# A change to a kernel

A Trainium2 kernel in raw Bass. Each change is traced through the code before it is run; then its result is given, and at the end why.

## The inputs

From the reference program:

~~~python
kernel_name = 'mk_seq_preln_d1_jaxref_r4_11a00e'
~~~

The reference program's inputs, by name, type and shape:

~~~text
L0_attn_x: float32 [2, 2048, 1024]
L0_attn_Wq_d: float32 [1024, 12]
L0_attn_bq_d: float32 [12]
L0_attn_W_qk: float32 [12, 128]
L0_attn_b_qk: float32 [128]
L0_attn_Wkv_d: float32 [1024, 4]
L0_attn_bkv_d: float32 [4]
L0_attn_Wv_u: float32 [4, 1024]
L0_attn_bv_u: float32 [1024]
L0_attn_Wo: float32 [1024, 1024]
L0_attn_bo: float32 [1024]
L0_ffn_lora_A: float32 [8, 16, 1024]
L0_ffn_lora_B: float32 [8, 1024, 16]
L0_ffn_W: float32 [1024, 1024]
L0_ffn_bias: float32 [1024]
L0_ffn_lora_weights: float32 [8]
~~~

## The kernel

This version passes the check below. Parts that the changes do not touch are left out, as marked.

~~~python
from contextlib import ExitStack
import concourse.bass as bass
from concourse import mybir
F32 = mybir.dt.float32
F32R = mybir.dt.float32r
BF16 = mybir.dt.bfloat16
I32 = mybir.dt.int32
ALU = mybir.AluOpType
ACT = mybir.ActivationFunctionType
AX = mybir.AxisListType
P = 128
N = 512
def build_block(nc, x, wq_d, bq_d, w_qk, b_qk, wkv_d, bkv_d, wv_u, bv_u, wo, bo,
                lora_a, lora_b, w_ffn, bias_ffn, lora_w, out):
    B, S, D = x.shape
    QL = wq_d.shape[1]
    L = wkv_d.shape[1]
    H = w_qk.shape[1] // L
# ... lines 19 to 22 left out
    SCALE = L ** -0.5
    BOUND_LIMIT = 30.0
    T = B * S
    CHUNKS = T // N
    CB = S // N
    TT = N // P
    KT = S // P
    KB = D // P
    G4 = H // 4
    W5 = L + 1
# ... lines 33 to 41 left out
    QROW = 16
    assert H * L == P and NL * RANK == P and D == 2 * N and HD == 32
    x_t = x.rearrange("b s d -> (b s) d").rearrange("(t p) d -> t p d", p=P)
    out_t = out.rearrange("b s d -> (b s) d").rearrange("(t p) d -> t p d", p=P)
    qd = nc.dram_tensor("q_parts", [H, KEYS, T], BF16, kind="Internal").ap()
    with ExitStack() as ctx:
        def sb(name, shape, dt):
            return ctx.enter_context(nc.sbuf_tensor(name, shape, dt))
        def sem(name):
            return ctx.enter_context(nc.semaphore(name))
        ps = ctx.enter_context(nc.psum_tensor("ps", [P, 8, N], F32))
        ident = sb("ident", [P, P], F32)
        ones = sb("ones", [P, P], F32)
        head_of_row = sb("head_of_row", [P, H], F32)
# ... lines 56 to 60 left out
        wqk_sb = sb("wqk_sb", [P, P], F32)
        bqk_sb = sb("bqk_sb", [P, 3], F32)
        sel_latent = sb("sel_latent", [P, P], F32)
# ... lines 64 to 66 left out
        shift_f = nc.alloc_sbuf_tensor_at("shift_f", [P, 2, N], F32, offset=lora_bt_at)
# ... lines 68 to 74 left out
        shift_parts = nc.alloc_sbuf_tensor_at("shift_parts", [P, PARTS, N], BF16, offset=o_t_at)
        xn_t_at = nc.sbuf_base
        xn_t = sb("xn_t", [P, 2, 2, KB, P], F32R)
        q_abs = nc.alloc_sbuf_tensor_at("q_abs", [P, CHUNKS, N], F32, offset=xn_t_at)
# ... lines 79 to 81 left out
        w_eff = nc.alloc_sbuf_tensor_at("w_eff", [P, 2, KB, D], F32R, offset=area_at)
# ... lines 83 to 85 left out
        x_turned = area[:, T + 2 * TT * D:T + 2 * TT * D + KB * N].rearrange("p (k n) -> p k n", k=KB)
        key_t = sb("key_t", [P, T], BF16)
        CW = 3 * W5
        c_wide = sb("c_wide", [P, T // P, CW + 32], F32)
# ... lines 90 to 99 stand in the diff
        o_q = sb("o_q", [P, TT, H * L], F32)
        recip = sb("recip", [P, TT, 4, 4], F32)
        y = sb("y", [P, TT, D], F32)
        xn = sb("xn", [P, TT, D], F32)
# ... lines 104 to 111 stand in the diff
        tight_f = sb("tight_f", [1, 1], F32)
        tight = sb("tight", [1, 1], I32)
        row_max = sb("row_max", [P, TT, H], F32)
        x_mv = sb("x_mv", [P, 2, TT, 2], F32)
# ... lines 116 to 122 left out
        wv_in = xn_b[0:L, 1, :]
        wkv_in = small[:, 0:KB * L].rearrange("p (k n) -> p k n", k=KB)
        wq_in = small[:, 32:32 + KB * QL].rearrange("p (k n) -> p k n", k=KB)
        coef = small[:, 136:137]
        wvbv_t = small[:, 144:144 + G4 * L + G4]
        wv_t = wvbv_t[:, 0:G4 * L].rearrange("p (g n) -> p g n", g=G4)
        bv_col = wvbv_t[:, G4 * L:G4 * L + G4]
        bias_row = small[0:1, 192:192 + P]
# ... lines 131 to 136 stand in the diff
        zero_ok = sem("zero_ok")
        wqk_zero = sem("wqk_zero")
        pool_zero = sem("pool_zero")
        bias_ps = sem("bias_ps")
        down_ok = sem("down_ok")
# ... lines 142 to 145 left out
        x_in = [[sem(f"x_in{ring}_{t}") for t in range(TT)] for ring in range(4)]
# ... lines 147 to 159 left out
        high_ready = sem("high_ready")
        q_ps = sem("q_ps")
        caug_ps = sem("caug_ps")
        caug_ready = sem("caug_ready")
# ... lines 164 to 171 left out
        bound_w_ready = sem("bound_w_ready")
        bound_ps = sem("bound_ps")
        bound_read = sem("bound_read")
# ... lines 175 to 181 stand in the diff
        m_loaded = sem("m_loaded")
        m_scores = sem("m_scores")
        m_max = sem("m_max")
# ... lines 185 to 211 left out
        last_normed = sem("last_normed")
        last_back = sem("last_back")
        last_high = sem("last_high")
# ... lines 215 to 221 stand in the diff
        BEHIND = 2
        UNITS = 2 * TT
        START = 2
        START_AT_2 = (t_moved, lat_ready, caug_ready, q_read, lat_split, caug_ps, q_ps, part_ready, spread_ps,
# ... lines 226 to 229 left out
        SHIFTS_0 = 16 * SHIFT_BLOCKS * (CB - 1)
# ... lines 231 to 251 left out
        STORE_AT = [min(-(-at // KT), G4 - 1) for at in TILE_END]
# ... lines 253 to 259 left out
        TURN_0_AT = 4 * KT + 3
        W_BEFORE = (4 * KT - W_AT) // 4
        @block.sync
        def _(sp):
            for s in START_AT_2:
                sp.sem_inc(s, START)
            for slot in range(2):
                sp.sem_inc(q_stored[slot], Q_STORES)
# ... lines 268 to 278 left out
            def store_q(c, slot):
                sp.wait_ge(q_split, c + 1)
                for i in range(BLOCKS):
                    sp.dma_start(qd[:, BLOCK_AT[i]:BLOCK_AT[i] + L, bass.ds(c * N, N)], q_parts[:, slot, QUERY_PART[i], :]).then_inc(q_stored[slot], 16)
# ... lines 283 to 296 left out
            def store_shifts(b, first, last):
                for j in range(first, last):
                    for i in range(SHIFT_BLOCKS):
                        sp.dma_start(qd[:, i * W5 + L, (b * CB + j) * N:(b * CB + j + 1) * N],
                                     shift_parts[32 * j:32 * j + H, QUERY_PART[i], :]
                                     ).then_inc(first_shift if b + j == 0 else shift_stored, 16)
            def load_q(c, g, slot, done):
                for h in range(4):
                    src = qd[bass.ds(g * 4 + h, 1), :, bass.ds(c * N, N)].rearrange("a r n -> (a r) n")
                    sp.dma_start(q_in[TILE * h:TILE * h + KEYS, slot, :], src).then_inc(done, 16)
            for c in (CHUNKS - 4, CHUNKS - 3):
                store_q(c, c % 2)
            sp.wait_ge(shift_split, 1)
# ... lines 310 to 314 left out
            store_shifts(0, 1, CB)
# ... lines 316 to 326 left out
            sp.wait_ge(shift_split, 2)
            store_shifts(1, 0, CB)
            for slot in range(2):
                sp.wait_ge(q_stored[slot], Q_STORES * (1 + CHUNKS // 2))
            sp.wait_ge(shift_stored, SHIFTS)
            sp.wait_ge(tight_ok, 1)
            with sp.If(sp.value_load(tight[:, :], min_val=0, max_val=1) < 1):
                sp.wait_ge(q_loaded[1], Q_LOADS)
                with sp.Fori(0, CHUNKS) as c:
# ... lines 336 to 340 left out
                    for i in range(SHIFT_BLOCKS):
                        sp.dma_start(qd[:, i * W5 + L, bass.ds(c * N, N)], shift_parts[0:H, QUERY_PART[i], :]).then_inc(m_stored, 16)
# ... lines 343 to 392 left out
        def _(pool):
            pool.memset(wqk_sb[:, :], 0.0).then_inc(wqk_zero, 1)
            pool.memset(bqk_sb[:, 2:3], 0.0).then_inc(wqk_zero, 1)
            pool.memset(ident[:, :], 0.0).then_inc(pool_zero, 1)
            pool.wait_ge(pool_zero, 1)
            pool.affine_select(out=ident[:, :], in_=ident[:, :], compare_op=ALU.not_equal, fill=1.0, base=0,
# ... lines 399 to 402 left out
            pool.memset(c_wide[:, :, :], 0.0).then_inc(zero_ok, 1)
            def deviations_x(c):
                slot = c % 2
                v, a, r = (x_r[:, slot, i, :] for i in range(3))
# ... lines 407 to 410 left out
                pool.tensor_scalar(v, x_mv[:, slot, :, 1], EPS, None, ALU.add).then_inc(p_r, 1)
                pool.wait_ge(p_r, n + 1)
                pool.tensor_scalar(r.bitcast(I32), v.bitcast(I32), -0.5, float(0x5F3759DF), ALU.mult, ALU.add).then_inc(p_r, 1)
                pool.wait_ge(p_r, n + 2)
                for i in range(3):
                    pool.tensor_tensor(a, r, r, ALU.mult).then_inc(p_r, 1)
                    pool.wait_ge(p_r, n + 3 + 4 * i)
                    pool.tensor_tensor(a, a, v, ALU.mult).then_inc(p_r, 1)
                    pool.wait_ge(p_r, n + 4 + 4 * i)
                    pool.tensor_scalar(a, a, -0.5, 1.5, ALU.mult, ALU.add).then_inc(p_r, 1)
                    pool.wait_ge(p_r, n + 5 + 4 * i)
                    pool.tensor_tensor(r, a, r, ALU.mult).then_inc(p_r, 1)
# ... lines 423 to 425 left out
                pool.tensor_tensor(diag[:, :, :], ident[:, :].unsqueeze(1).to_broadcast([P, TT, P]),
                                   r.unsqueeze(2).to_broadcast([P, TT, P]), ALU.mult).then_inc(diag_ready, 1)
            def split_q(c):
                slot = c % 2
                rest, parts = part_f[:, 1, :], q_parts[:, slot]
                pool.wait_ge(q_here[slot], 2 * (c // 2) + 2)
# ... lines 432 to 444 left out
            with pool.Fori(0, CHUNKS) as c:
                for t in range(TT):
                    pool.wait_ge(x_back[t], (c + 1) * 16)
                    pool.tensor_tensor(y[:, t, :], y[:, t, :], attn_bias[:, :], ALU.add).then_inc(xb_ready, 1)
                for t in range(TT):
                    pool.wait_ge(xn_ready, (CHUNKS + c) * TT + t + 1)
                    pool.wait_ge(t_ready, START + CHUNKS * KB + (c * TT + t) * 2 + 2)
                    pool.tensor_tensor(y[:, t, :], y[:, t, :], ffn_bias[:, :], ALU.add).then_inc(yb_ready, 1)
        @block.scalar
        def _(act):
# ... lines 455 to 465 stand in the diff
                act.wait_ge(down_done, c * KB + kb + 1)
                nc.scalar.activation(x_turned[:, kb, :], ps[:, kb % 4, :], ACT.Copy).then_inc(t_moved, 1)
            def move_latents(c, slot):
                act.wait_ge(lat_split, START + c - 1)
                act.wait_ge(spread_ps, START + c + 1)
                nc.scalar.activation(lat[:, slot, :], ps[:, 5, :], ACT.Identity, bias=down_bias[:, 0:1]
                                     ).then_inc(lat_ready, 1)
            def round_latents(c, slot):
                nc.scalar.activation(part_high[:, slot, :], ps[:, 5, :], ACT.Identity, bias=down_bias[:, 0:1]
                                     ).then_inc(high_ready, 1)
            def move_values(c):
                act.wait_ge(caug_ps, START + c + 1)
                nc.scalar.activation(c_wide[:, bass.ds(c * TT, TT), CW:CW + W5],
                                     ps[:, 6, :].rearrange("p (t m) -> p t m", t=TT)[:, :, 0:W5], ACT.Copy
                                     ).then_inc(caug_ready, 1)
            def move_q_abs(c):
                act.wait_ge(q_ps, START + c + 1)
                nc.scalar.activation(q_abs[:, c, :], ps[:, 7, :], ACT.Abs, bias=bqk_sb[:, 1:2], scale=SCALE).then_inc(q_read, 1)
            def move_q(c, slot, rounds):
                act.wait_ge(q_stored[slot], Q_STORES * (rounds + 1))
                act.wait_ge(q_ps, START + c + 1)
                nc.scalar.activation(q_parts[:, slot, 0, :], ps[:, 7, :], ACT.Identity, bias=bqk_sb[:, 1:2], scale=SCALE
                                     ).then_inc(q_here[slot], 1)
                nc.scalar.activation(q_f32[:, bass.ds(c * N, N)], ps[:, 7, :], ACT.Identity, bias=bqk_sb[:, 1:2], scale=SCALE
                                     ).then_inc(q_here[slot], 1)
            def move_r(c):
                act.wait_ge(r_ps, c + 1)
                act.wait_ge(part_ready, START + c)
                nc.scalar.activation(o_sb[:, :], ps[:, 5, :], ACT.Copy).then_inc(r_moved, 1)
            def move_chunk(c):
                for kb in range(KB):
                    move_turned(c, kb)
# ... lines 498 to 518 stand in the diff
                with act.Fori(0, CHUNKS) as c:
                    nc.scalar.activation(lat[:, 0, :], q_f32[:, bass.ds(c * N, N)], ACT.Abs).then_inc(m_abs, 1)
                    act.wait_ge(m_used, 1)
                    act.sem_inc(m_used, -1)
            def exps(c, first):
# ... lines 524 to 530 stand in the diff
                            act.wait_ge(pv_done, c * STEPS + step - PROBS + 1)
                        nc.scalar.activation(probs[:, (c * STEPS + step) % PROBS, bass.ts(pair, 2 * N)],
                                             ps[:, 2 * (i % SCORE_SLOTS):2 * (i % SCORE_SLOTS) + 2, :]
                                             .rearrange("p a n -> p (a n)"),
# ... lines 535 to 540 left out
            for t in range(TT):
                nc.scalar.activation(o_sb[:, bass.ts(t, P)], ps[:, SUMS, bass.ts(t, P)], ACT.Copy).then_inc(last_o, 1)
            for t in range(TT):
                act.wait_ge(last_back, t + 1)
                nc.scalar.activation(o_t[:, 0, bass.ts(t, P)], ps[:, BACK_BANK[t], 0:P], ACT.Copy).then_inc(last_high, 1)
            for t in range(TT):
                act.wait_ge(ffn_ready, START + (p * TT + max(t - 1, 0)) * 2)
                for u in range(2):
                    act.wait_ge(t_ready, START + CHUNKS * KB + (p * TT + t) * 2 + u + 1)
                    nc.scalar.activation(xn_t[:, t % 2, 0, 4 * u:4 * u + 4, :].rearrange("p a n -> p (a n)"),
                                         ps[:, 4 + u, :], ACT.Copy).then_inc(y_high, 1)
# ... lines 552 to 565 stand in the diff
                    if kb == 0:
                        pe.wait_ge(x_in[c % RING][t], 16 * (c // RING + 1))
                    last = nc.tensor.transpose(ps[:, kb % 4, bass.ts(t, P)], x_tiles[c % RING][:, t, bass.ts(kb, P)], ident[:, :])
                last.then_inc(t_ready, 1)
            def turn_first():
                for t in range(TT):
                    pe.wait_ge(x_in[0][t], 16)
                    for kb in range(4):
# ... lines 574 to 585 stand in the diff
                                            start=(four == 0), stop=(four == 1))
                last.then_inc(down_done, 4)
            def spread_r(c):
                pe.wait_ge(diag_ready, c + 1)
                pe.wait_ge(high_ready, c)
                nc.tensor.matmul(ps[:, 5, :], ones[:, :], diag[:, :, :].rearrange("p t n -> p (t n)"), start=True, stop=True
                                 ).then_inc(r_ps, 1)
            def sum_parts(c):
                pe.wait_ge(part_ready, START + c + 1)
                pe.wait_ge(r_moved, c + 1)
                nc.tensor.matmul(ps[:, 5, :], spread[:, :], down_part[:, :], start=True, stop=True).then_inc(spread_ps, 1)
# ... lines 597 to 602 stand in the diff
                    pe.wait_ge(bound_read, 1)
                for t in range(TT):
                    last = nc.tensor.transpose(ps[:, 6, bass.ts(t, P)], lat[:, slot, bass.ts(t, P)], ident[:, :])
                last.then_inc(caug_ps, 1)
# ... lines 607 to 617 stand in the diff
                pe.wait_ge(q_read, START + (b + 1) * CB)
                for j in range(CB):
                    last = nc.tensor.matmul(ps[32 * j:32 * j + H, bank, :], bound_w[:, b, :], q_abs[:, b * CB + j, :],
                                            start=True, stop=True)
                last.then_inc(bound_ps, 1)
            def stage1(c):
                for kb in range(KB):
                    if c or kb >= 4:
                        turn_x(c, kb)
                    if kb == 3 and c == 0:
                        turn_first()
# ... lines 629 to 634 stand in the diff
                    if kb == 2 and c == CHUNKS - 1:
                        pe.wait_ge(caug_ready, START + c - 1)
# ... lines 637 to 668 stand in the diff
                for b in range(B):
                    with pe.Fori(b * CB, (b + 1) * CB) as c:
                        with pe.Fori(0, G4):
                            pe.wait_ge(m_loaded, Q_LOADS)
                            pe.sem_inc(m_loaded, -Q_LOADS)
                            for u in range(4 * TT):
                                if u >= 2:
                                    pe.wait_ge(m_max, u - 1)
                                for n in range(KT // 4):
                                    last = nc.tensor.matmul(ps[:, 4 * (u % 2) + n, :],
                                                            q_in[TILE * (u // TT):TILE * (u // TT) + KEYS, 1, bass.ts(u % TT, P)],
# ... lines 680 to 687 left out
                        nc.tensor.matmul(ps[0:H, 6, :], bound_w[:, b, :], lat[:, 0, :], start=True, stop=False).then_inc(m_used, 1)
                        for t in range(TT):
                            last = nc.tensor.matmul(ps[0:H, 6, bass.ts(t, P)], row_max[:, t, :], ident[:, :],
# ... lines 691 to 696 left out
            def turn_values():
                pe.wait_ge(lora_in, LORA_IN)
                for g in range(G4):
                    nc.tensor.transpose(ps[:, SHARED, bass.ts(g, L)], wv_in[:, bass.ts(g, P)], ident[0:L, 0:L])
                nc.tensor.transpose(ps[:, SHARED, G4 * L:G4 * L + G4], bv_rows, ident[0:G4, 0:G4]).then_inc(prep_ps, 1)
            def turn_lora(m):
                free_bank(m - 1)
                for a in range(4):
                    last = nc.tensor.transpose(ps[:, SHARED, bass.ts(a, P)],
                                               lora_b_sb[:, (m - PREP_LORA) * 4 + a].rearrange("p n r -> p (n r)"), ident[:, :])
                last.then_inc(prep_ps, 1)
            def times_wo(m, weights, odd):
# ... lines 709 to 712 left out
                for g in range(odd, G4, 2):
                    i = g // 2
                    last = nc.tensor.matmul(ps[32 * i:32 * i + 32, SHARED, :], weights[:, g, :],
                                            w_stage[half][:, g // 2, bass.ts(g % 2, N)], start=(odd == 0), stop=(odd == 1))
# ... lines 717 to 722 left out
            def turn_w(k):
# ... lines 724 to 728 left out
                for a in range(4):
                    last = nc.tensor.transpose(ps[:, SHARED, bass.ts(a, P)], w_stage[half][:, a, bass.ts(kb, P)], ident[:, :])
                last.then_inc(prep_ps, 1)
            def lora_update(k):
                free_bank(PREP_W + 2 * k + 1)
                nc.tensor.matmul(ps[:, SHARED, :], lora_a_sb[:, bass.ts(k % KB, P)],
                                 lora_bt[:, bass.ts(k // KB, N)], start=True, stop=True).then_inc(prep_ps, 1)
            def prepare(g, kt):
                step = g * KT + kt
# ... lines 738 to 752 left out
            def scores(c, b, step, first):
                g, kt = divmod(step, KT)
# ... lines 755 to 757 left out
                for h in range(4):
                    at = 2 * ((i + h // 2) % SCORE_SLOTS) + h % 2
                    last = nc.tensor.matmul(ps[:, at, :], key_t[TILE * h:TILE * h + KEYS, bass.ts(b * KT + kt, P)],
# ... lines 761 to 763 left out
            def values(c, b, step):
                g, kt = divmod(step, KT)
                at = CW - W5 * (g % 4)
                pe.wait_ge(exp_done, 2 * (c * STEPS + step) + 2)
                for h in range(4):
                    last = nc.tensor.matmul(ps[32 * h:32 * h + 32, SUMS, :], c_wide[:, b * KT + kt, at:at + 32],
                                            probs[:, (c * STEPS + step) % PROBS, bass.ts(h, N)], start=(kt == 0 and g % 4 == 0),
                                            stop=(kt == KT - 1 and g % 4 == 3))
                last.then_inc(pv_done, 1)
            def turn_o(c, half):
                pe.wait_ge(o_moved, 2 * c + half + 1)
                for t in range(TT):
                    last = nc.tensor.transpose(ps[:, SHARED, bass.ts(t, P)], o_sb[:, bass.ts(t, P)], ident[:, :])
                last.then_inc(o_turned, 1)
            THREE = ((0, 0), (0, 1), (1, 0))
            def turn_back(p):
                pe.wait_ge(o_normed, (p + 1) * 2)
                for t in range(TT):
                    last = nc.tensor.transpose(ps[:, SHARED, bass.ts(t, P)], o_q[:, t, :], ident[:, :])
                last.then_inc(o_back, 1)
            def project(p, t, n, bank):
                for i, (a, b) in enumerate(THREE):
                    last = nc.tensor.matmul(ps[:, bank, :], o_t[:, a, bass.ts(t, P)], w_vo[:, b, bass.ts(n, N)],
                                            start=(i == 0), stop=(i == 2))
                last.then_inc(proj_ready, 1)
            def turn_y(p, t, u, bank):
                for a in range(4):
                    last = nc.tensor.transpose(ps[:, bank, bass.ts(a, P)], y[:, t, bass.ts(4 * u + a, P)], ident[:, :])
                last.then_inc(t_ready, 1)
            def dense(p, t, half, kb, bank):
                for i, (a, b) in enumerate(THREE):
                    last = nc.tensor.matmul(ps[:, bank, :], xn_t[:, t % 2, a, kb, :], w_eff[:, b, kb, bass.ts(half, N)],
# ... lines 796 to 799 left out
            def dense_burst(p, t, half, j):
                size = BURST[t][half]
                for kb, i in PRODUCTS[size * j:size * (j + 1)]:
                    a, b = THREE[i]
                    last = nc.tensor.matmul(ps[:, SHARED, :], xn_t[:, t % 2, a, kb, :], w_eff[:, b, kb, bass.ts(half, N)],
# ... lines 805 to 847 left out
            def attention(c, b, b_before=None):
                first = b_before is None
                for g in range(G4):
                    for kt in range(KT):
                        step = g * KT + kt
                        scores(c, b, step, first)
                        if first and step < BEHIND:
                            keep_busy(8, SHARED if step else 2 * SCORE_SLOTS - 1)
                        if kt == KT - 1 and c * G4 + g + 1 < CHUNKS * G4:
                            pe.wait_ge(q_loaded[(g + 1) % 2], ((c * G4 + g + 1) // 2 + 1) * Q_LOADS)
                        if step % 2 == 0:
# ... lines 859 to 861 left out
                            if step:
                                if first and step == BEHIND:
                                    pe.wait_ge(bound_read, 2)
                                if (step - BEHIND) % (4 * KT) == 0 and not (first and g == 0):
# ... lines 866 to 881 left out
            for c in range(1, CHUNKS):
                attention(c, c // CB, (c - 1) // CB)
            for step in range(STEPS - BEHIND, STEPS):
                values(CHUNKS - 1, B - 1, step)
# ... lines 886 to 888 left out
            for t in range(TT):
                pe.wait_ge(last_o, t + 1)
                nc.tensor.transpose(ps[:, t, 0:P], o_sb[:, bass.ts(t, P)], ident[:, :]).then_inc(last_turned, 1)
            def back_last(t):
                pe.wait_ge(last_normed, t + 1)
                nc.tensor.transpose(ps[:, BACK_BANK[t], 0:P], o_q[:, t, :], ident[:, :]).then_inc(last_back, 1)
# ... lines 895 to 931 left out
        def _(dve):
            class Chain:
                def __init__(self, s):
                    self.sem, self.n = s, 0
                def put(self, ins):
                    self.n += 1
                    ins.then_inc(self.sem, 1)
                def wait(self):
                    dve.wait_ge(self.sem, self.n)
                def then(self, ins):
                    self.put(ins)
                    self.wait()
# ... lines 944 to 946 left out
            def measure(ch, tile, t):
                for n in range(2):
                    ch.put(nc.vector.bn_stats(stats[:, t, n, :], tile[:, t, bass.ts(n, N)]))
            def deviations(ch, slot=0, tiles=range(TT)):
                ch.wait()
                for t in tiles:
                    ch.put(nc.vector.bn_aggr(mv[:, t, :], stats[:, t, :, :].rearrange("p n s -> p (n s)")))
                ch.wait()
                lo, hi = tiles[0], tiles[-1] + 1
                v, r, a = nw[:, slot, 0, lo:hi], nw[:, slot, 3, lo:hi], nw[:, slot, 1, lo:hi]
                ch.then(nc.vector.tensor_scalar(v, mv[:, lo:hi, 1], EPS, None, ALU.add))
                ch.then(nc.vector.tensor_scalar(a.bitcast(I32), v.bitcast(I32), 1, None, ALU.logical_shift_right))
                ch.then(nc.vector.tensor_scalar(r.bitcast(I32), a.bitcast(I32), -1.0, float(0x5F3759DF), ALU.mult, ALU.add))
                for _ in range(3):
                    ch.then(nc.vector.scalar_tensor_tensor(out=a, in0=r, scalar=-0.5, in1=r, op0=ALU.mult, op1=ALU.mult))
                    ch.then(nc.vector.tensor_tensor(a, a, v, ALU.mult))
                    ch.then(nc.vector.scalar_tensor_tensor(out=r, in0=a, scalar=1.5, in1=r, op0=ALU.add, op1=ALU.mult))
                ch.end()
            def centre(ch, rows, at):
                total = row_sum[:, at:at + 1]
                ch.then(nc.vector.tensor_reduce(total, rows, AX.X, ALU.add))
                ch.then(nc.vector.tensor_scalar(total, total, -1.0 / D, None, ALU.mult))
                ch.then(nc.vector.tensor_scalar(rows, rows, total, None, ALU.add))
# ... lines 970 to 976 left out
            def split_shift(rows, bank, done, largest=None, then=None, beside=None):
                ch = Chain(v_shift)
                shift, rest = shift_f[0:rows, 0, :], shift_f[0:rows, 1, :]
                parts = shift_parts[0:rows]
                if largest is not None:
                    ch.then(nc.vector.tensor_reduce(largest, ps[0:rows, bank, :], AX.X, ALU.max))
                if then:
                    then()
# ... lines 985 to 995 stand in the diff
                nc.vector.tensor_tensor(parts[:, 2, :], rest, parts[:, 1, :], ALU.subtract).then_inc(done, 1)
            def split_three_pass(high, low, bank_part, moved):
                ch = Chain(v_hi)
                ch.then(nc.vector.tensor_copy(high, bank_part))
                ch.end()
                nc.vector.tensor_tensor(low, bank_part, high.bitcast(F32), ALU.subtract).then_inc(moved, 1)
            def statistics(c):
                ch = Chain(v_ln)
                for t in range(TT):
                    dve.wait_ge(x_in[c % RING][t], 16 * (c // RING + 1))
                    measure(ch, x_tiles[c % RING], t)
                averages(ch, c)
            def averages(ch, c):
# ... lines 1009 to 1011 left out
                for t in range(TT):
                    ch.put(nc.vector.bn_aggr(x_mv[:, c % 2, t, :], stats[:, t, :, :].rearrange("p n s -> p (n s)")))
                ch.end()
                dve.sem_inc(x_measured, 1)
            def scale_parts(c):
                dve.wait_ge(spread_ps, START + c)
                dve.wait_ge(q_ps, START + c)
# ... lines 1019 to 1036 stand in the diff
                ch.then(nc.vector.tensor_copy(part_b[:, :], rest))
# ... lines 1038 to 1054 stand in the diff
            ch = Chain(v_set)
            ch.put(nc.vector.memset(bias_row, 0.0))
            ch.put(nc.vector.tensor_copy(sel_latent[:, :].rearrange("p (h d) -> p h d", d=L),
                                         ident[:, 0:L].unsqueeze(1).to_broadcast([P, H, L])))
            ch.put(nc.vector.tensor_reduce(head_of_row[:, :], ident[:, :].rearrange("p (h d) -> p h d", d=L), AX.X, ALU.add))
            for i in range(2):
                ch.put(nc.vector.tensor_reduce(less_high[:, i:i + 1], ident[:, :].rearrange("p (h r) -> p h r", r=TILE)
                                               [:, :, BLOCK_AT[KEY_PART.index(i + 1)]:KEYS], AX.XY, ALU.add))
            ch.put(nc.vector.tensor_reduce(fold[:, :], ident[:, :].rearrange("p (i m) -> p m i", m=32), AX.X, ALU.add))
            ch.wait()
            for i in range(BLOCKS):
                ch.put(nc.vector.tensor_copy(spread[:, :].rearrange("p (h r) -> p h r", r=TILE)[:, :, BLOCK_AT[i]:BLOCK_AT[i] + L],
                                             fold[:, 0:L].unsqueeze(1).to_broadcast([P, 4, L])))
# ... lines 1068 to 1071 left out
            dve.wait_ge(w_in, W_IN)
            ch.put(nc.vector.tensor_scalar(less_high[:, :], less_high[:, :], -1.0, None, ALU.mult))
            ch.put(nc.vector.tensor_copy(w_down[:, :, 0:L], wkv_in))
            for i in range(BLOCKS):
                ch.put(nc.vector.tensor_copy(bias_row.rearrange("p (h r) -> p h r", r=TILE)[:, :, BLOCK_AT[i]:BLOCK_AT[i] + L],
                                             bkv_row.unsqueeze(1).to_broadcast([1, 4, L])))
            for i in range(SHIFT_BLOCKS):
                at = W5 * i + L
                ch.put(nc.vector.memset(bias_row.rearrange("p (h r) -> p h r", r=TILE)[:, :, at:at + 1], 1.0))
            ch.put(nc.vector.tensor_copy(w_down[:, :, QROW:QROW + QL], wq_in))
            ch.wait()
            ch.end()
            dve.sem_inc(down_ok, 1)
# ... lines 1085 to 1088 left out
            dve.wait_ge(bias_ps, 1)
            nc.vector.tensor_copy(down_bias[:, :], ps[:, 7, 0:1]).then_inc(down_ok, 1)
            ch = Chain(v_set)
            ch.then(nc.vector.tensor_reduce(w_mean[:, :], ps[:, 7, 32:32 + KB * 32].rearrange("p (k n) -> p n k", n=32), AX.X, ALU.add))
# ... lines 1093 to 1121 stand in the diff
                with dve.Fori(0, CHUNKS) as c:
                    with dve.Fori(0, G4) as g:
                        for u in range(4 * TT):
                            dve.wait_ge(m_scores, u + 1)
                            nc.vector.tensor_reduce(row_max[:, u % TT, bass.ds(g * 4 + u // TT, 1)],
                                                    ps[:, 4 * (u % 2):4 * (u % 2) + KT // 4, :], AX.XY, ALU.max
# ... lines 1128 to 1131 left out
                    split_shift(H, 6, m_split)
            dve.wait_ge(shift_stored, SHIFTS)
            dve.wait_ge(prep_ps, 1)
            nc.vector.tensor_copy(wvbv_t, ps[:, SHARED, 0:G4 * L + G4]).then_inc(prep_ok, 1)
            ch = Chain(v_set)
            ch.put(nc.vector.memset(lv[:, :, :], 0.0))
            ch.put(nc.vector.memset(bv_wide[:, :, :], 0.0))
            ch.wait()
            ch.end()
            for half in range(2):
                m = PREP_LORA + half
                dve.wait_ge(prep_ps, m)
                nc.vector.tensor_scalar(lora_bt[:, bass.ts(half, N)], ps[:, SHARED, :], coef, LORA_SCALE,
                                        ALU.mult, ALU.mult).then_inc(prep_ok, 1)
            dve.wait_ge(prep_ok, 1)
            for odd in range(2):
                for h in range(4):
                    at = 16 * odd + L * h
                    nc.vector.tensor_copy(lv[32 * h:32 * h + 32, odd::2, at:at + L], wv_t[32 * h:32 * h + 32, odd::2, :])
# ... lines 1151 to 1154 left out
            for half in range(2):
                m = PREP_VO + half
                dve.wait_ge(prep_ps, m)
                split_three_pass(w_vo[:, 0, bass.ts(half, N)], w_vo[:, 1, bass.ts(half, N)], ps[:, SHARED, :], prep_ok)
# ... lines 1159 to 1162 left out
            for half in range(2):
                m = PREP_BIAS + half
                dve.wait_ge(prep_ps, m)
                nc.vector.tensor_tensor(attn_bias[:, bass.ts(half, N)], ps[:, SHARED, :], attn_bias[:, bass.ts(half, N)],
                                        ALU.add).then_inc(prep_ok, 1)
            def move_w(k):
                m, kb, cols = PREP_W + 2 * k, k % KB, bass.ts(k // KB, N)
# ... lines 1170 to 1175 left out
                ch.then(nc.vector.tensor_tensor(base, ps[:, SHARED, :], base, ALU.add))
                ch.end()
                split_three_pass(w_eff[:, 0, kb, cols], w_eff[:, 1, kb, cols], base, prep_ok)
            def move_o(c, half, first=False):
                dve.wait_ge(pv_done, (c * 2 + half + 1) * 4 * KT)
# ... lines 1181 to 1183 left out
            def norm_o(c, half):
# ... lines 1185 to 1188 left out
                nc.vector.reciprocal(recip[:, :, :, :], turned[:, :, :, :, L]).then_inc(v_rec, 1)
                dve.wait_ge(v_rec, c * 2 + half + 1)
                for t in range(TT):
                    last = nc.vector.tensor_tensor(
                        o_q[:, t, 64 * half:64 * half + 64].rearrange("p (g h d) -> p h g d", h=4, d=L),
                        turned[:, t, :, :, 0:L], recip[:, t, :, :].unsqueeze(3).to_broadcast([P, 4, 4, L]), ALU.mult)
# ... lines 1195 to 1199 left out
            def residual(p, t, banks, ch):
                dve.wait_ge(xb_ready, p * TT + t + 1)
                for n in range(2):
                    dve.wait_ge(proj_ready, START + (p * TT + t) * 2 + n + 1)
                    nc.vector.tensor_tensor(y[:, t, bass.ts(n, N)], ps[:, banks[n], :], y[:, t, bass.ts(n, N)], ALU.add
                                            ).then_inc(y_ready, 1)
                    dve.wait_ge(y_ready, START + (p * TT + t) * 2 + n + 1)
                    ch.put(nc.vector.bn_stats(stats[:, t, n, :], y[:, t, bass.ts(n, N)]))
# ... lines 1208 to 1214 left out
            def add_dense(p, t, half, bank=SHARED):
                dve.wait_ge(yb_ready, p * TT + t + 1)
                dve.wait_ge(ffn_ready, START + (p * TT + t) * 2 + half + 1)
                nc.vector.scalar_tensor_tensor(out=y[:, t, bass.ts(half, N)], in0=ps[:, bank, :], scalar=nw[:, 0, 3, t:t + 1],
                                               in1=y[:, t, bass.ts(half, N)], op0=ALU.mult, op1=ALU.add
# ... lines 1220 to 1257 left out
            def norm_last(t):
                dve.wait_ge(last_turned, t + 1)
                turned = ps[:, t, 0:P].rearrange("p (h m) -> p h m", h=4)[:, :, 0:4 * W5].rearrange("p h (g d) -> p h g d", d=W5)
                nc.vector.reciprocal(recip[:, t, :, :], turned[:, :, :, L]).then_inc(last_rec, 1)
                dve.wait_ge(last_rec, t + 1)
                nc.vector.tensor_tensor(o_q[:, t, 64:128].rearrange("p (g h d) -> p h g d", h=4, d=L),
                                        turned[:, :, :, 0:L], recip[:, t, :, :].unsqueeze(3).to_broadcast([P, 4, 4, L]),
                                        ALU.mult).then_inc(last_normed, 1)
            def split_last(t):
                dve.wait_ge(last_high, t + 1)
                nc.vector.tensor_tensor(o_t[:, 1, bass.ts(t, P)], ps[:, BACK_BANK[t], 0:P],
                                        o_t[:, 0, bass.ts(t, P)].bitcast(F32), ALU.subtract).then_inc(last_low, 1)
# ... lines 1270 to 1322 left out
~~~

## The check

Each version is built for the chip and then run in the instruction-level simulator with its race detector on. The run must end, and the outputs must be finite and agree with the reference within bounds. A version can fail by a data race, a semaphore race, a deadlock, NaN or inf, wrong values, a read of memory that it has not written, or a refusal by the build. The simulator fills memory that was never written with NaN and refuses most reads of bytes that still belong to an earlier tile. The race detector takes semaphore waits and drains, with what follows from them, as order. Queue order serves between TensorE's matmuls and transposes, except in the row-tile case below; on another engine it does not order a compute instruction's write after an earlier compute instruction's read, whatever the distance. It also counts as data races, when nothing orders them, two engines on one PSUM bank and 32-partition quadrant, reads included; two matmuls from different row tiles of one tiling mode into one bank and quadrant; and two Pool instructions in which different Q7 cores both read or both write the same 16 partitions, the cores being counted from each operand's start partition. A wait on an engine's compute instruction covers its earlier compute instructions. Most reads of SBUF or PSUM bytes last written under another tensor's name are refused, padding included.

## Change 1, to the kernel above

~~~diff
--- before.py
+++ after.py
@@ -90,10 +90,10 @@
         q_in = sb("q_in", [P, 2, N], BF16)
         probs_at = nc.sbuf_base
         probs = sb("probs", [P, PROBS, 4 * N], F32)
-        lat = nc.alloc_sbuf_tensor_at("lat", [P, 2, N], F32, offset=probs_at)
-        down_part = nc.alloc_sbuf_tensor_at("down_part", [P, N], F32, offset=probs_at + 4 * 2 * N)
-        part_b = nc.alloc_sbuf_tensor_at("part_b", [P, N], BF16, offset=probs_at + 4 * 3 * N)
-        part_high = nc.alloc_sbuf_tensor_at("part_high", [P, 2, N], BF16, offset=probs_at + 4 * 4 * N)
+        part_high = nc.alloc_sbuf_tensor_at("part_high", [P, 2, N], BF16, offset=probs_at + 4 * 7 * N)
+        lat = nc.alloc_sbuf_tensor_at("lat", [P, 2, N], F32, offset=probs_at + 4 * 8 * N)
+        down_part = nc.alloc_sbuf_tensor_at("down_part", [P, N], F32, offset=probs_at + 4 * 10 * N)
+        part_b = nc.alloc_sbuf_tensor_at("part_b", [P, N], BF16, offset=probs_at + 4 * 11 * N)
         q_parts = sb("q_parts_sb", [P, 2, PARTS, N], BF16)
         part_f = sb("part_f", [P, 2, N], F32)
         o_sb = sb("o_sb", [P, N], F32)
@@ -104,8 +104,8 @@
         stats = sb("stats", [P, TT, 2, 6], F32)
         mv = sb("mv", [P, TT, 2], F32)
         nw = sb("nw", [P, 2, 4, TT], F32)
-        c_max = sb("c_max", [P, CHUNKS], F32)
-        c_maxb = sb("c_maxb", [P, B], F32)
+        c_top = sb("c_top", [P, B, L], F32)
+        c_most = sb("c_most", [L, B], F32)
         bound_w = sb("bound_w", [P, B, H], F32)
         small = sb("small", [P, 512], F32)
         bound_max = sb("bound_max", [P, B + 1], F32)
@@ -131,6 +131,8 @@
         bkv_row = small[0:1, 320:320 + L]
         bv_rows = small[0:G4, 384:384 + P]
         w_in = sem("w_in")
+        wqk_in = sem("wqk_in")
+        query_ps = sem("query_ps")
         lora_in = sem("lora_in")
         stage_in = [sem("stage_in0"), sem("stage_in1")]
         const_ok = sem("const_ok")
@@ -175,7 +177,9 @@
         shift_split = sem("shift_split")
         first_shift = sem("first_shift")
         shift_stored = sem("shift_stored")
-        c_max_ready = sem("c_max_ready")
+        c_top_ready = sem("c_top_ready")
+        c_turned = sem("c_turned")
+        c_most_ready = sem("c_most_ready")
         min_ready = sem("min_ready")
         tight_ps = sem("tight_ps")
         tight_ok = sem("tight_ok")
@@ -215,7 +219,8 @@
         last_low = sem("last_low")
         y_high = sem("y_high")
         block = ctx.enter_context(nc.Block())
-        W_IN = 9 * 16
+        W_IN = 3 * 16
+        WQK_IN = 6 * 16
         LORA_IN = (6 + KB) * 16
         PAIRS = 2 * KT
         STEPS = G4 * KT
@@ -455,11 +460,11 @@
             act.dma_start(wkv_in, wkv_d.rearrange("(k p) n -> p k n", p=P)).then_inc(w_in, 16)
             act.dma_start(wq_in, wq_d.rearrange("(k p) n -> p k n", p=P)).then_inc(w_in, 16)
             act.dma_start(bkv_row, bkv_d.rearrange("(a n) -> a n", a=1)).then_inc(w_in, 16)
-            act.dma_start(bqk_sb[:, 0:1], b_qk.rearrange("(p a) -> p a", a=1)).then_inc(w_in, 16)
+            act.dma_start(bqk_sb[:, 0:1], b_qk.rearrange("(p a) -> p a", a=1)).then_inc(wqk_in, 16)
             act.wait_ge(wqk_zero, 2)
             for i in range(4):
-                act.dma_start(wqk_sb[32 * i + QROW:32 * i + QROW + QL, :], w_qk).then_inc(w_in, 16)
-            act.dma_start(bqk_sb[QROW:QROW + QL, 2:3], bq_d.rearrange("(p a) -> p a", a=1)).then_inc(w_in, 16)
+                act.dma_start(wqk_sb[32 * i + QROW:32 * i + QROW + QL, :], w_qk).then_inc(wqk_in, 16)
+            act.dma_start(bqk_sb[QROW:QROW + QL, 2:3], bq_d.rearrange("(p a) -> p a", a=1)).then_inc(wqk_in, 16)
             act.sem_inc(down_done, KB)
             def move_turned(c, kb):
                 act.wait_ge(t_ready, START + c * KB + kb + 1)
@@ -498,21 +503,23 @@
                     if kb == 4 and c:
                         move_latents(c - 1, (c - 1) % 2)
                         round_latents(c - 1, (c - 1) % 2)
-                    if kb == KB - 1:
+                    if kb == 1 and c == 1:
+                        move_r(0)
+                    if kb == KB - 1 and c:
                         move_r(c)
                     if kb == KB - 1 and c:
                         move_values(c - 1)
                         move_q(c - 1, (c - 1) % 2, (c - 1) // 2)
                         move_q_abs(c - 1)
             move_chunk(0)
-            act.wait_ge(down_ok, 3)
+            act.wait_ge(down_ok, 4)
             act.wait_ge(zero_ok, 1)
             for c in range(1, CHUNKS):
                 move_chunk(c)
             move_latents(CHUNKS - 1, 1)
+            move_values(CHUNKS - 1)
             move_q_abs(CHUNKS - 1)
             round_latents(CHUNKS - 1, 1)
-            move_values(CHUNKS - 1)
             move_q(CHUNKS - 1, 1, CHUNKS // 2 - 1)
             act.wait_ge(tight_ok, 1)
             with act.If(act.value_load(tight[:, :], min_val=0, max_val=1) < 1):
@@ -524,7 +531,7 @@
                 for step in range(STEPS):
                     for pair in range(2):
                         i = 2 * (c * STEPS + step) + pair
-                        if i == 0:
+                        if i == 3:
                             act.wait_ge(lat_split, START + CHUNKS)
                         act.wait_ge(s_ready, i + 1)
                         if pair == 0 and c * STEPS + step >= PROBS:
@@ -552,14 +559,21 @@
         @block.tensor
         def _(pe):
             pe.wait_ge(const_ok, 4)
+            def keep_busy(times, bank, tile=wqk_sb):
+                for _ in range(times):
+                    nc.tensor.transpose(ps[:, bank, 0:P], tile[:, :], ident[:, :])
+            WARM = (2, 6, 4)
+            keep_busy(16, 5, ident)
             def first_weights():
                 pe.wait_ge(w_in, W_IN)
                 pe.wait_ge(down_ok, 1)
                 nc.tensor.matmul(ps[:, 7, 0:1], bias_row, ones[0:1, 0:1], start=True, stop=True)
-                nc.tensor.matmul(ps[:, 7, 1:2], wqk_sb[0:32, :], bqk_sb[0:32, 2:3], start=True, stop=True)
                 last = nc.tensor.matmul(ps[:, 7, 32:32 + KB * 32], ones[:, :], w_down[:, :, :].rearrange("p k n -> p (k n)"),
                                         start=True, stop=True)
                 last.then_inc(bias_ps, 1)
+            def query_bias():
+                pe.wait_ge(wqk_in, WQK_IN)
+                nc.tensor.matmul(ps[:, 6, 0:1], wqk_sb[0:32, :], bqk_sb[0:32, 2:3], start=True, stop=True).then_inc(query_ps, 1)
             def turn_x(c, kb):
                 pe.wait_ge(t_moved, START + c * KB + kb - 3)
                 for t in range(TT):
@@ -574,12 +588,14 @@
                         last = nc.tensor.transpose(ps[:, kb, bass.ts(t, P)], x_tiles[0][:, t, bass.ts(kb, P)], ident[:, :])
                         if t == TT - 1:
                             last.then_inc(t_ready, 1)
+                    if t < TT - 1:
+                        keep_busy(WARM[t], 5, ident)
             def down(c, four):
                 pe.wait_ge(t_moved, START + c * KB + 4 * four + 4)
                 if four == 0:
                     pe.wait_ge(part_ready, START + c)
                 if c == 0 and four == 0:
-                    pe.wait_ge(down_ok, 4)
+                    pe.wait_ge(down_ok, 3)
                 for i in range(4):
                     k = 4 * four + i
                     last = nc.tensor.matmul(ps[32 * i:32 * i + 32, 4, :], w_down[:, k, :], x_turned[:, k, :],
@@ -597,6 +613,10 @@
             def turn_latents(c, slot):
                 pe.wait_ge(lat_ready, START + c + 1)
                 pe.wait_ge(caug_ready, START + c)
+                if c == 0:
+                    pe.wait_ge(down_ok, 4)
+                if c == CHUNKS - 4:
+                    pe.wait_ge(c_most_ready, 1)
                 if c == CHUNKS - 3:
                     pe.wait_ge(bound_w_ready, 1)
                 if c == CHUNKS - 2:
@@ -607,11 +627,12 @@
             def queries(c):
                 pe.wait_ge(q_read, START + c)
                 nc.tensor.matmul(ps[:, 7, :], wqk_sb[:, :], down_part[:, :], start=True, stop=True).then_inc(q_ps, 1)
+            def turn_largest(b, bank):
+                pe.wait_ge(c_top_ready, b + 1)
+                nc.tensor.transpose(ps[0:L, bank, 0:P], c_top[:, b, :], ident[:, :]).then_inc(c_turned, 1)
             def largest(b, bank):
-                pe.wait_ge(c_max_ready, b + 1)
-                if b == B - 1:
-                    pe.wait_ge(high_ready, CHUNKS)
-                nc.tensor.matmul(ps[:, bank, 0:1], sel_latent[:, :], c_maxb[:, b:b + 1], start=True, stop=True
+                pe.wait_ge(c_most_ready, b + 1)
+                nc.tensor.matmul(ps[:, bank, P:P + 1], sel_latent[0:L, :], c_most[:, b:b + 1], start=True, stop=True
                                  ).then_inc(bound_w_ps, 1)
             def bounds(b, bank):
                 pe.wait_ge(bound_w_ready, b + 1)
@@ -629,6 +650,11 @@
                         first_weights()
                     if kb == 1 and c:
                         down(c - 1, 1)
+                    if kb == 1 and c == 1:
+                        spread_r(0)
+                    if kb == 2 and c == CHUNKS - 3:
+                        pe.wait_ge(caug_ready, START + c - 1)
+                        turn_largest(0, 6)
                     if kb == 2 and c == CHUNKS - 2:
                         pe.wait_ge(caug_ready, START + c - 1)
                         largest(0, 6)
@@ -637,32 +663,34 @@
                         bounds(0, 6)
                     if kb == 3 and c:
                         sum_parts(c - 1)
+                    if kb == 4 and c == 0:
+                        query_bias()
                     if kb == 5:
                         down(c, 0)
                     if kb == 6 and c:
                         turn_latents(c - 1, (c - 1) % 2)
                         queries(c - 1)
-                    if kb == KB - 1:
+                    if kb == KB - 1 and c:
                         spread_r(c)
-            def keep_busy(times, bank):
-                for _ in range(times):
-                    nc.tensor.transpose(ps[:, bank, 0:P], wqk_sb[:, :], ident[:, :])
             for c in range(CHUNKS):
                 stage1(c)
             down(CHUNKS - 1, 1)
             keep_busy(6, 0)
             sum_parts(CHUNKS - 1)
+            keep_busy(5, 0)
+            turn_latents(CHUNKS - 1, 1)
             queries(CHUNKS - 1)
-            turn_latents(CHUNKS - 1, 1)
+            turn_largest(1, 4)
             keep_busy(2, 0)
-            largest(1, 5)
-            keep_busy(4, 0)
+            largest(1, 4)
+            keep_busy(2, 0)
             pe.wait_ge(caug_ready, START + CHUNKS)
             bounds(1, 6)
             keep_busy(12, 0)
             pe.wait_ge(min_ready, 1)
-            nc.tensor.matmul(ps[0:1, 4, 0:P], bound_max[:, B:B + 1], ident[:, :], start=True, stop=True).then_inc(tight_ps, 1)
+            nc.tensor.matmul(ps[0:1, 4, 2 * P:3 * P], bound_max[:, B:B + 1], ident[:, :], start=True, stop=True).then_inc(tight_ps, 1)
             keep_busy(4, 0)
+            pe.wait_ge(high_ready, CHUNKS)
             pe.wait_ge(tight_ok, 1)
             with pe.If(pe.value_load(tight[:, :], min_val=0, max_val=1) < 1):
                 pe.wait_ge(bound_read, 2)
@@ -985,11 +1013,12 @@
                 ch.then(nc.vector.tensor_scalar(shift, ps[0:rows, bank, :], -1.0, None, ALU.mult))
                 dve.sem_inc(bound_read, 1)
                 if then:
+                    beside()
                     dve.wait_ge(first_shift, SHIFT_BLOCKS * 16)
                     dve.wait_ge(shift_stored, SHIFTS_0)
                 ch.then(nc.vector.tensor_copy(parts[:, 0, :], shift))
                 ch.then(nc.vector.tensor_tensor(rest, shift, parts[:, 0, :], ALU.subtract))
-                if beside:
+                if beside and not then:
                     beside()
                 ch.then(nc.vector.tensor_copy(parts[:, 1, :], rest))
                 ch.end()
@@ -1019,18 +1048,13 @@
                 dve.wait_ge(down_done, (c + 2) * KB)
                 dve.wait_ge(r_moved, c + 1)
                 nc.vector.tensor_tensor(down_part[:, :], ps[:, 4, :], o_sb[:, :], ALU.mult).then_inc(part_ready, 1)
-            def split_latents(c, slot, meanwhile=None):
+            def split_latents(c, slot):
                 ch = Chain(v_lat)
                 cols = bass.ds(c * N, N)
                 src = lat[:, slot, :]
                 dve.wait_ge(lat_split, START + c)
                 dve.wait_ge(lat_ready, START + c + 1)
                 rest = part_f[:, 0, :]
-                if meanwhile:
-                    ch.then(nc.vector.tensor_reduce(c_max[:, bass.ds(c, 1)], src, AX.X, ALU.max, apply_absolute_value=True))
-                    meanwhile()
-                else:
-                    ch.put(nc.vector.tensor_reduce(c_max[:, bass.ds(c, 1)], src, AX.X, ALU.max, apply_absolute_value=True))
                 dve.wait_ge(high_ready, c + 1)
                 ch.then(nc.vector.scalar_tensor_tensor(out=rest, in0=part_high[:, slot, :], scalar=less_high[:, 0:1], in1=src,
                                                        op0=ALU.mult, op1=ALU.add))
@@ -1038,17 +1062,22 @@
                 ch.end()
                 nc.vector.scalar_tensor_tensor(out=key_t[:, cols], in0=part_b[:, :], scalar=less_high[:, 1:2], in1=rest,
                                                op0=ALU.mult, op1=ALU.add).then_inc(lat_split, 1)
-            def largest(b):
-                nc.vector.tensor_reduce(c_maxb[:, b:b + 1], c_max[:, bass.ts(b, CB)], AX.X, ALU.max).then_inc(c_max_ready, 1)
+            def largest_of_rows(b):
+                dve.wait_ge(caug_ready, START + (b + 1) * CB)
+                nc.vector.tensor_reduce(c_top[:, b, :], c_wide[:, b * KT:(b + 1) * KT, CW:CW + L].rearrange("p t l -> p l t"),
+                                        AX.X, ALU.max, apply_absolute_value=True).then_inc(c_top_ready, 1)
+            def largest(b, bank):
+                dve.wait_ge(c_turned, b + 1)
+                nc.vector.tensor_reduce(c_most[:, b:b + 1], ps[0:L, bank, 0:P], AX.X, ALU.max).then_inc(c_most_ready, 1)
             def weigh(b, bank):
                 dve.wait_ge(bound_w_ps, b + 1)
-                nc.vector.tensor_scalar(bound_w[:, b, :], head_of_row[:, :], ps[:, bank, 0:1], None, ALU.mult
+                nc.vector.tensor_scalar(bound_w[:, b, :], head_of_row[:, :], ps[:, bank, P:P + 1], None, ALU.mult
                                         ).then_inc(bound_w_ready, 1)
             def judge():
                 nc.vector.tensor_reduce(bound_max[:, B:B + 1], bound_max[:, 0:B], AX.X, ALU.max).then_inc(min_ready, 1)
                 dve.wait_ge(tight_ps, 1)
                 ch = Chain(v_set)
-                ch.then(nc.vector.tensor_reduce(tight_f[:, :], ps[0:1, 4, 0:P], AX.X, ALU.max))
+                ch.then(nc.vector.tensor_reduce(tight_f[:, :], ps[0:1, 4, 2 * P:3 * P], AX.X, ALU.max))
                 ch.end()
                 nc.vector.tensor_scalar(tight[:, :], tight_f[:, :], BOUND_LIMIT, None, ALU.is_le).then_inc(tight_ok, 1)
             dve.wait_ge(const_ok, 4)
@@ -1093,29 +1122,30 @@
             ch.end()
             nc.vector.scalar_tensor_tensor(out=w_down[:, :, :], in0=w_mean[:, :].unsqueeze(1).to_broadcast([P, KB, 32]),
                                            scalar=-1.0 / D, in1=w_down[:, :, :], op0=ALU.mult, op1=ALU.add).then_inc(down_ok, 1)
-            nc.vector.tensor_scalar(bqk_sb[:, 1:2], ps[:, 7, 1:2], bqk_sb[:, 0:1], SCALE, ALU.add, ALU.mult).then_inc(down_ok, 1)
+            dve.wait_ge(query_ps, 1)
+            nc.vector.tensor_scalar(bqk_sb[:, 1:2], ps[:, 6, 0:1], bqk_sb[:, 0:1], SCALE, ALU.add, ALU.mult).then_inc(down_ok, 1)
             statistics(1)
             for c in range(1, CHUNKS):
                 scale_parts(c - 1)
-                if c == 1:
-                    statistics(2)
+                if c == CB + 1:
+                    largest(0, 6)
                 if c == CHUNKS - 2:
                     weigh(0, 6)
-                if 2 <= c < CHUNKS - 1:
+                if c >= 2:
                     split_latents(c - 2, c % 2)
-                if c == CHUNKS - 2:
-                    split_latents(c - 1, 1 - c % 2)
-                if c == CB + 1:
-                    largest(0)
-                if c + 2 < CHUNKS:
-                    statistics(c + 2)
+                if c + 1 < CHUNKS:
+                    statistics(c + 1)
+                if c == CB:
+                    largest_of_rows(0)
             dve.wait_ge(bound_ps, 1)
             split_shift(P, 6, shift_split, bound_max[:, 0:1], None,
                         lambda: (split_latents(CHUNKS - 2, 0), scale_parts(CHUNKS - 1)))
-            split_latents(CHUNKS - 1, 1, lambda: (largest(1), weigh(1, 5)))
+            largest_of_rows(1)
+            largest(1, 4)
+            weigh(1, 4)
             dve.wait_ge(shift_split, 1)
             dve.wait_ge(bound_ps, 2)
-            split_shift(P, 6, shift_split, bound_max[:, 1:2], judge)
+            split_shift(P, 6, shift_split, bound_max[:, 1:2], judge, lambda: split_latents(CHUNKS - 1, 1))
             dve.wait_ge(tight_ok, 1)
             with dve.If(dve.value_load(tight[:, :], min_val=0, max_val=1) < 1):
                 dve.wait_ge(shift_stored, SHIFTS)
~~~

### Trace

1. The diff in order, no judgement.
 - `part_high`, `lat`, `down_part`, `part_b` move to offsets 28N, 32N, 40N, 44N bytes inside `probs`.
 - `c_max`/`c_maxb` become `c_top` [P,B,L] and `c_most` [L,B].
 - Semaphores `wqk_in`, `query_ps`, `c_top_ready`, `c_turned`, `c_most_ready` replace `c_max_ready`; `W_IN` is 3*16, `WQK_IN` 6*16.
 - Scalar: `move_r(0)` moves to chunk 1, kb 1; `down_ok` wait becomes 4; `move_values` comes earlier at the end; the `lat_split` wait moves from i 0 to i 3.
 - Tensor: warm-up transposes into bank 5; `query_bias` into bank 6; `down` waits `down_ok` 3; `turn_largest` and `largest` in banks 6 and 4; `spread_r(0)` in stage 1; the tail is reordered; a `high_ready` wait is added.
 - Vector: `largest_of_rows`, `largest`, `weigh` at column P, `statistics` one chunk later, and the last `split_latents` inside `split_shift` after `judge`.

2. Sizes. `wv_t` placement at `16 * odd + L * h` over four heads fits L=4; `H * L == P` gives H=32, and `shift_parts[32 * j ...]` fits CB=4, CHUNKS=8, B=2. Old maxima took 8*4 + 2*4 = 40 bytes a partition, new ones 2*4*4 + 2*4 = 40. Net four more semaphores; the total cannot be formed.

3. Does the new overlay lie under the right exp writes? A `probs` slot is 16N bytes, a pair half 8N. i=0,1,2 write 0–24N, i=3 writes 24N–32N, i=4 32N–40N, i=5 40N–48N. `part_high` is 28N–32N, `lat` 32N–40N, `down_part` 40N–44N, `part_b` 44N–46N. The first overlapped write is i=3, where `act.wait_ge(lat_split, START + CHUNKS)` stands, covering the vector reads. Tensor reads (`queries(7)`, `turn_latents(7)`) precede the scores behind `s_ready`. The overlay fits three slots; `PROBS` itself is left out. With `BEHIND = 2`, three is consistent.

4. Weights. `w_in` receives wkv, wq, bkv: 48 = `W_IN`. `wqk_in` receives b_qk, four w_qk, bq: 96 = `WQK_IN`. The vector engine reads `bqk_sb[:, 0:1]` after `query_ps`, which follows the tensor wait on `wqk_in`. Closed.

5. `down_ok` counts: set-up 1, `down_bias` 2, `w_down` 3, bias column 4. `down(0,0)` needs the centred `w_down`: 3 suffices. The scalar engine uses `bqk_sb[:, 1:2]` only after 4. Could this lock? `query_bias` at stage 0, kb 4 waits only for DMAs, and stage 0 scalar work is `move_turned` alone, with `down_done` starting at 8. No cycle. Bank 6 is read for the bias; `turn_latents(0)` waits `down_ok` 4 before rewriting it, and `queries(0)` on bank 7 follows that wait.

6. Warm transposes read `ident` after `const_ok` 4 and write bank 5; the first bank-5 reader is `move_r(0)`, after `spread_r(0)` on the same tensor queue. The default-tile calls on `wqk_sb` come after `query_bias` waited. WARM has three entries, used for t 0..2. Clean.

7. `spread_r(0)` in stage 1 kb 1: the queue runs `down(0,1)`, `spread_r(0)`, then `sum_parts(0)` at kb 3 on `r_moved` 1. The scalar queue after `move_turned(1,1)` waits `r_ps` 1; that move needed `down_done` 10, given by `down(0,0)` (12). `scale_parts(0)` needs `down_done` 16 and `r_moved` 1. `spread_r(1)` waits `high_ready` 1 before overwriting bank 5. `move_r(1)` waits `part_ready` START+1 before overwriting `o_sb`. Order holds.

8. `statistics(c + 1)` at vector iteration c: chunk c+1's `spread_r` runs in stage c+1, kb 7, while iteration c needs only stage c's kb 1 through `scale_parts(c-1)`. The pool loop is left out, so its interleaving is not judged. The printed chain has no cycle.

9. First maximum. At c=4 `largest_of_rows(0)` waits `caug_ready` START+4, set by `move_values(3)` in scalar chunk 4, kb 7; before it `move_r(4)` needs `statistics(4)`, done at iteration 3, and part 3, done at the start of iteration 4. It reads `c_wide[:, 0:16, 15:19]`, all written by four chunks. Stage 5 kb 2 waits `caug_ready` START+4, then transposes [P,4] into `ps[0:4,6,0:128]`. Iteration 5 reduces it after `c_turned` 1; `turn_latents(4)` waits `c_most_ready` 1 before rewriting bank 6. Stage 6 kb 2 writes column 128 after `caug_ready` START+5, `weigh(0,6)` reads it, `turn_latents(5)` waits `bound_w_ready` 1. Every bank-6 handover has a wait.

10. Values: `sel_latent[p, h*L+d]` is `ident[p, d]`, so rows 0..3 suffice and the product gives `c_most[d]` on row h*L+d, as before. The c_wide columns are transposes of `lat` rows 0..3, and the token maximum over partition and tile is the same maximum. K=4 operands start at partition 0.

11. Tail. `split_latents` runs 0..5 in the loop (c=2..7), 6 in the first `beside`, 7 in the second. `bound_read` 1 is raised before that first `beside`, which lets `turn_latents(6)` and `queries(6)` go, which `scale_parts(7)` needs. Then `turn_latents(7)`, scalar `move_values(7)`, `largest_of_rows(1)` on START+8, `turn_largest(1, 4)`. Bank 4's earlier reader, `scale_parts(7)`, precedes `c_top_ready` 2 on the vector engine. `largest(1, 4)` waits `c_most_ready` 2; `bounds(1, 6)` waits `bound_w_ready` 2, so the tight product in columns 256–383 follows the weigh read. The scalar order values, q_abs, round matches the tensor order; `queries(7)` waits on nothing later.

12. `tight_ok` now comes before `split_latents(7)`. Can attention read unfinished keys? The first chunks score batch 0, whose key columns are from chunks 0..3, split long before. Batch 1 scores come after exps past i=3, hence after `lat_split` START+8. On the slow path, the `lat[:, 0, :]` write uses slot 0 while split 7 reads slot 1; later `m_max` increments follow the split in vector order. The waits of split 7 (`lat_ready`, `high_ready` 8) are met before the scalar engine's `tight_ok` wait, so no lock.

13. Bank 5 at attention: `keep_busy(8, ...)` and scores write it, while `round_latents(7)` reads it; the new `pe.wait_ge(high_ready, CHUNKS)` closes that. Bank 7 with `move_q(7)`: if SCORE_SLOTS is 3 (its definition is left out), step 1 reuses banks 0 and 1, so an exp after `move_q(7)` has finished before the SHARED transposes. The Trainium skill calls two engines on one bank and quadrant a PSUM_COLLISION; these waits keep them apart.

14. Chains: judge uses `v_set`, the splits `v_lat`, the shift `v_shift`, so nested counts do not mix. `rest` and `part_b` reuse is held by `lat_split` START+7.

15. No fault was found. The riskiest access is exp writing over `part_high` and `lat` while split 7 runs after `tight_ok`; the wait at i == 3 closes it. Left-out lines (`PROBS`, `SCORE_SLOTS`, the pool loop) keep some doubt. The forecast is a pass.

Verdict before the run: it passes the check (chance of passing: 80 in 100).

### Result

The version passed the check. It also gave the right result on a Trainium2 chip.

## Why change 1 passed

A near version failed with a data race:

~~~text
PsumBankConflict: PSUM bank conflict (core 0): PE WRITE(ps) and the earlier Activation READ(ps) both use PSUM bank 5, partitions 0-31, and nothing orders them: the earlier instruction is Activation instruction #127 and engine PE is only synchronized with Activation instructions through #126.
Prior Instruction I-1492 : ACT Activation out=[dt.bfloat16@part_high_53_set+512:[[1024, 128], [1, 512]]] in=[dt.float32@ps_set+2560:[[4096, 128], [1, 512]], dt.float32@down_bias_set:[[1, 128], [1, 1]], 1, 0] func=ActivationFunctionType.Identity  update:S[high_ready]++1
[cut]
~~~

From that version to this one:

~~~diff
--- before.py
+++ after.py
@@ -691,4 +691,5 @@
             nc.tensor.matmul(ps[0:1, 4, 2 * P:3 * P], bound_max[:, B:B + 1], ident[:, :], start=True, stop=True).then_inc(tight_ps, 1)
             keep_busy(4, 0)
+            pe.wait_ge(high_ready, CHUNKS)
             pe.wait_ge(tight_ok, 1)
             with pe.If(pe.value_load(tight[:, :], min_val=0, max_val=1) < 1):
~~~

The weakest place is bank 5 after the tail. `round_latents(CHUNKS - 1, 1)` reads `ps[:, 5, :]` on the scalar engine after `move_values` and `move_q_abs`, while the tensor engine goes on towards attention.

The old `largest(1, 5)` held `pe.wait_ge(high_ready, CHUNKS)`, and the old last `split_latents`, which waits `high_ready`, ran before `judge`. The change removes both orders: `largest` uses bank 4, and `split_latents(CHUNKS - 1, 1)` follows `judge`, so `tight_ok` no longer implies that the rounding has ended. The new wait before `pe.wait_ge(tight_ok, 1)` restores the order, since `round_latents` raises `high_ready`.

Without it, the message names an Activation read at `ps_set+2560`, which is 5*512, writing `part_high` at +512, slot 1: the last rounding. The tensor engine is ordered only through #126, likely `move_q_abs(CHUNKS - 1)`, whose `q_read` the last `bounds` awaits; #127 is the next one.

The writing instruction is cut. It is likely the first `keep_busy(8, SHARED if step else 2 * SCORE_SLOTS - 1)`, bank 5 if `SCORE_SLOTS` is 3.

The deciding rule, two engines on one bank and quadrant need an order, stands in the message and in the Trainium skill's PSUM page, which makes it a hardware error. The near version on a chip: not run.

The trace in hindsight. The forecast was right. Step 13 decided it: it names `round_latents(7)` on bank 5 and the new wait, the one line the near version lacks. Step 15 ranks the `probs` overlay as riskiest instead.

Step 8 is false in "iteration c needs only stage c's kb 1": iteration 5 waits `c_turned` and iteration 6 waits `bound_w_ps`, both raised at kb 2 of their stages, and iteration 4 waits in `largest_of_rows(0)` for `caug_ready` START+4, which `move_values(3)` raises after `move_r(4)` and so after `spread_r(4)` at kb 7 of stage 4. No cycle follows: kb 2 precedes the `spread_r` at kb 7, and `spread_r(4)` needs `statistics(4)`, done at iteration 3, while the wait in iteration 4 stands after `statistics(5)`.

Steps 3, 8 and 13 rested on left-out `PROBS`, the pool loop and `SCORE_SLOTS`. The pass settles, for the simulated schedule, that no race or deadlock arose there.

To carry over. When a matmul is moved to another PSUM bank, or work is moved behind a flag such as `tight_ok`, list each wait that went with it and check that the old bank's last reader is still ordered before its next writer.
